# A change to a kernel

A Trainium2 kernel in raw Bass. Each change is traced through the code before it is run; then its result is given, and at the end why.

## The inputs

From the reference program:

~~~python
kernel_name = 'mk_conv_attn_hybrid_d2_conv_nhwc1024_r4_ac42e3'
~~~

The reference program's inputs, by name, type and shape:

~~~text
x: float32 [16, 16, 16, 256]
L0_conv_t: float32 [16]
L0_conv_weights1: float32 [16, 16, 16, 2]
L0_conv_ke_weights: float32 [4, 8, 32]
L0_conv_ke_bias: float32 [1, 1, 32]
L1_attn_W_q: float32 [256, 256]
L1_attn_W_k: float32 [256, 256]
L1_attn_W_v: float32 [256, 256]
L1_attn_W_o: float32 [256, 256]
L1_ffn_router_w: float32 [256, 8]
L1_ffn_w_fc: float32 [8, 256, 1024]
L1_ffn_w_proj: float32 [8, 1024, 256]
~~~

## The kernel

This version passes the check below. Parts that the changes do not touch are left out, as marked.

~~~python
from contextlib import ExitStack
import numpy as np
import concourse.bass as bass
from concourse import mybir
F32 = mybir.dt.float32
BF16 = mybir.dt.bfloat16
F32R = mybir.dt.float32r
I32 = mybir.dt.int32
ALU = mybir.AluOpType
ACT = mybir.ActivationFunctionType
AX_X = mybir.AxisListType.X
P = 128
B, HT, WI, D = 16, 16, 16, 256
TOK = B * HT * WI
SEQ = HT * WI
NT = TOK // P
DH = D // P
MODES = 16
# ... lines 19 to 25 left out
E, DFF = 8, 1024
FC = DFF // P
PICKS = 2
BATCHES = (0, 4), (4, 4), (8, 3), (11, 2), (13, 3)
BT = 2 * max(n for _, n in BATCHES)
KNOWN = 1
EARLY = sum(BATCHES[KNOWN])
# ... lines 33 to 35 left out
GS = 256
UNIT = GS // 2
UNITS = (TOK * PICKS - E) // UNIT + E
FULL = TOK * PICKS // GS
HALVES = UNITS - 2 * FULL
GROUPS = FULL + HALVES
assert HALVES >= E - 1
ROW_W, ROW_ID = D, D + E
ROW = D + E + 1
REGION = TOK + GS
LATE = 3
RESIDENT = E - LATE
AHEAD = 6
# ... lines 49 to 65 left out
CONV_PARTS = (NG * WI * 2, NG * WI * 2, 3 * MC, DH * MC, 2 * P, 2)
# ... lines 67 to 70 left out
def constants():
# ... lines 72 to 95 left out
    numbers = np.broadcast_to(np.arange(FULL)[None, :, None], (P, FULL, E))
# ... lines 97 to 101 left out
def hybrid_block(nc, x_tok_d, x_ch_d, time_in_d, conv_in_d, w_in_d, attn_in_d, w_ffn_d, c_ident_d, c_idft_d, c_fill_d,
                 c_ids_d, c_numbers_d, out_d, slots_d):
    with ExitStack() as ctx:
# ... lines 105 to 107 left out
        def place(area, name, shape, dt=F32):
            at = filled.setdefault(area, AREAS[area][0])
            size = -(-int(np.prod(shape[1:])) * 4 // 32) * 32
            assert at + size <= AREAS[area][1], (area, name)
            filled[area] = at + size
            return nc.alloc_sbuf_tensor_at(name, shape, dt, offset=start + at)
# ... lines 114 to 132 left out
        def tl(name, shape, dt=F32):
            return place("tail", name, shape, dt)
# ... lines 135 to 140 left out
        def sem(name):
            return ctx.enter_context(nc.semaphore(name))
# ... lines 143 to 145 left out
        table = place("always", "table", [P, 4, GROUPS], I32)
        order = place("always", "order", [P, E], I32)
# ... lines 148 to 152 left out
        mixr_w, mixi_w, masks, dft, group, bias = split(conv_in[:, :], CONV_PARTS)
# ... lines 154 to 189 left out
        ranks, regions = experts[:, 0:E], experts[:, E:2 * E]
# ... lines 191 to 204 left out
        rows = place("sent", "rows", [P, NT, ROW])
# ... lines 206 to 228 left out
        before = tl("before", [P, E * BT])
# ... lines 230 to 234 left out
        tail_f = tl("tail_f", [P, E])
        tail = place("always", "tail", [P, E], I32)
        numbers = place("always", "numbers", [P, FULL, E])
        carry_known = tl("carry_known", [P, E])
# ... lines 239 to 250 stand in the diff
        half_past = place("always", "half_past", [P, 3, HALVES, E])
        half_plan = place("always", "half_plan", [P, 5, HALVES])
        w_ffn = place("weights", "w_ffn", [P, E, DH * DFF + FC * D])
        h_low = [place("h_low", "h_lo0", [P, FC // 2, GS], F32R)]
# ... lines 255 to 267 left out
        ld_emb, ld_qkvo, ld_conv, ld_attn, ld_ident, ld_idft = (
            sem(n) for n in ("ld_emb", "ld_qkvo", "ld_conv", "ld_attn", "ld_ident", "ld_idft"))
        ld_x = [sem("ld_x_first"), sem("ld_x_rest")]
        ld_xc = [sem(f"ld_xc{c}") for c in range(CHUNKS)]
        emb_step, emb_ready, sin_ready, temb_mm, temb_step, temb_ready = (
            sem(n) for n in ("emb_step", "emb_ready", "sin_ready", "temb_mm", "temb_step", "temb_ready"))
        mix_built, wabs_step, wabs_ready, norm_mm, inv_step, inv_ready = (
            sem(n) for n in ("mix_built", "wabs_step", "wabs_ready", "norm_mm", "inv_step", "inv_ready"))
        qkvo_mm, qkvo_ready = sem("qkvo_mm"), sem("qkvo_ready")
        gn_raw, gn_stats, gn_mm, gn_sq, gn_var, gn_sd, gn_inv, gn_rs, gn_done, gn_done_dve = (
            sem(n) for n in ("gn_raw", "gn_stats", "gn_mm", "gn_sq", "gn_var", "gn_sd", "gn_inv", "gn_rs", "gn_done", "gn_done_dve"))
        dft_mm, z_ready, mix_mm, spec_ready = (sem(n) for n in ("dft_mm", "z_ready", "mix_mm", "spec_ready"))
        idft_step, idft_ready = sem("idft_step"), sem("idft_ready")
        spec_upper, idft_mm, x1_ready, xn_ready = (
            sem(n) for n in ("spec_upper", "idft_mm", "x1_ready", "xn_ready"))
        colsum_mm, route_w, vot_mm, vot_ready, ride_mm, ride_ready = (
            sem(n) for n in ("colsum_mm", "route_w", "vot_mm", "vot_ready", "ride_mm", "ride_ready"))
        stats_ready, mv_ready, var_ready, roots_ready, shift_ready = (
            sem(n) for n in ("stats_ready", "mv_ready", "var_ready", "roots_ready", "shift_ready"))
        t1_mm, xnt_ready, g_mm, gt_ready, v_mm, v_ready, s_mm = (
            sem(n) for n in ("t1_mm", "xnt_ready", "g_mm", "gt_ready", "v_mm", "v_ready", "s_mm"))
        mask_ready, nmax_ready, probs_ready, pt_mm, pt_ready, pv_mm, rinv_ready = (
            sem(n) for n in ("mask_ready", "nmax_ready", "probs_ready", "pt_mm", "pt_ready", "pv_mm", "rinv_ready"))
        x2_ready, xn2_ready, ride_read, logits_ready, gap_scaled = (
            sem(n) for n in ("x2_ready", "xn2_ready", "ride_read", "logits_ready", "gap_scaled"))
        power_ready = sem("power_ready")
        ld_route, ld_numbers, ids_ready, pick_step, ones_ready = (
            sem(n) for n in ("ld_route", "ld_numbers", "ids_ready", "pick_step", "ones_ready"))
        pool_passed, dve_passed, sp_passed, act_passed = (
            sem(n) for n in ("pool_passed", "dve_passed", "sp_passed", "act_passed"))
        top_step, gap_ready, ratio_ready, weights_ready, before_ready = (
            sem(n) for n in ("top_step", "gap_ready", "ratio_ready", "weights_ready", "before_ready"))
        where_mm, where_read, slot_step, slot_ready = (
            sem(n) for n in ("where_mm", "where_read", "slot_step", "slot_ready"))
        stored_first, stored_next, stored_last = sem("stored_first"), sem("stored_next"), sem("stored_last")
# ... lines 303 to 310 stand in the diff
            sem(n) for n in ("counts_mm", "plan_step", "plan_ready", "filled_up", "idle_stored"))
        ld_w = sem("ld_w")
        xg_loaded, xg_t_mm, x_hi_ready, x_lo_ready, meta_read, up_mm, gelu_done, h_hi_ready, h_ready = (
            sem(n) for n in ("xg_loaded", "xg_t_mm", "x_hi_ready", "x_lo_ready", "meta_read", "up_mm", "gelu_done", "h_hi_ready", "h_ready"))
        fc_hi_ready, fc_lo_ready, pj_hi_ready, down_mm, y_ready, id_ready, y_added = (
            sem(n) for n in ("fc_hi_ready", "fc_lo_ready", "pj_hi_ready", "down_mm", "y_ready", "id_ready", "y_added"))
        pj_lo_ready = [sem(f"pj_lo_ready{a}") for a in range(2)]
# ... lines 318 to 333 left out
        STORED_FIRST = 9
        def conv_rows_gone(eng):
            eng.wait_ge(stored_first, 16 * (STORED_FIRST + 1))
            eng.wait_ge(xn2_ready, 2 * STORED_FIRST)
        def slots_there(eng):
            eng.wait_ge(scattered_early, SENT * EARLY)
            eng.wait_ge(scattered_ending, SENT * (B - EARLY))
            eng.wait_ge(filled_up, 16 * E)
# ... lines 342 to 347 left out
        def planned(eng, g):
            if isinstance(g, int) and g == AHEAD:
                eng.wait_ge(plan_ready, 2)
            if isinstance(g, int) and g == FULL:
                eng.wait_ge(halves_ready, 1)
        def load_group(eng, g):
            n = parts_of(g)
            at_row = eng.value_load(table[0:1, 1, bass.ds(g, 1)], min_val=0, max_val=IDLE_ROW)
            eng.dma_start(xg[:, 0:n, :], slots_d[bass.ds(at_row, n * P)].rearrange("(s p) r -> p s r", p=P)).then_inc(xg_loaded, 16)
        SENT = 16 * 2 * PICKS
        def batch_at(last_and):
            return [j for j, (b, n) in enumerate(BATCHES) if b + n - 1 == last_and]
# ... lines 360 to 374 left out
        def relieved(g):
            return isinstance(g, int) and g < AHEAD
# ... lines 377 to 380 left out
        def g_on(g):
            return not isinstance(g, int) or 0 <= g < GROUPS
# ... lines 383 to 452 left out
        def _(pool):
# ... lines 454 to 490 left out
            def scatter(b, s, n):
# ... lines 492 to 496 left out
                nc.gpsimd.indirect_dma_start(
                    slots_d, bass.IndirectOffsetOnAxis(ap=slot[:, n, t:t + 1], axis=0), rows[:, t, :],
                    None).then_inc(scattered_early if b < EARLY else scattered_ending, 16)
# ... lines 500 to 513 left out
            nc.gpsimd.tensor_copy(rows[:, :, ROW_ID].bitcast(I32), ids[:, :]).then_inc(ids_ready, 1)
            pool.wait_ge(ids_ready, 1)
            run_attention(pool, pool_slot)
            def add(g):
# ... lines 518 to 520 left out
                pool.wait_ge(meta_read, g * 2 + 2)
# ... lines 522 to 530 left out
            def proj_lower(g, halves=range(2)):
                planned(pool, g)
                e = pool.value_load(table[0:1, 0, bass.ds(g, 1)], min_val=0, max_val=E - 1)
                for a in halves:
                    pool.wait_ge(pj_hi_ready, g * 2 + a + 1)
                    nc.gpsimd.tensor_tensor(
                        pj_lo[:, 4 * a:4 * a + 4, :],
                        w_ffn[:, bass.ds(e, 1), (2 + a) * DFF:(3 + a) * DFF].rearrange("p a (c d) -> p (a c) d", d=D),
                        pj_hi[:, 4 * a:4 * a + 4, :].bitcast(F32), ALU.subtract).then_inc(pj_lo_ready[a], 1)
# ... lines 540 to 546 stand in the diff
                    add(g - 1)
                scatter_some(4)
                assert g < AHEAD - 2 or not left
            proj_lower(AHEAD)
# ... lines 551 to 559 left out
        def _(act):
# ... lines 561 to 569 left out
            def normalised(c, tiles):
                act.wait_ge(gn_rs, c + 1)
                for n in tiles:
                    tile = gn_tile(c, n)
                    nc.scalar.activation(tile, tile, ACT.Identity, scale=grs[:, c, n:n + 1],
                                         bias=gnb[:, c, n:n + 1]).then_inc(gn_done, 1)
# ... lines 576 to 586 left out
            nc.scalar.activation(tpow[:, :], tabs[:, :], ACT.Exp, scale=-1.0).then_inc(exp_loaded, 1)
# ... lines 588 to 590 left out
            def copy(out, src, done, **kw):
                nc.scalar.activation(out, src, ACT.Copy, **kw).then_inc(done, 1)
# ... lines 593 to 612 left out
            def pick_ratio(j):
                act.wait_ge(gap_scaled, j + 1)
                if later(j):
                    act.wait_ge(weights_ready, j)
                t = tiles_in(j)
                nc.scalar.activation(ratio[:, 0:t], gap[:, 0:t], ACT.Exp).then_inc(ratio_ready, 1)
# ... lines 619 to 627 left out
            def upper_spec(p):
# ... lines 629 to 632 left out
                copy(spec_parts[MC:2 * MC, p % 2, :], this, spec_upper)
            def normalise(b, k, n, out, ready):
                act.wait_ge(shift_ready, k + 2)
                x_in = x[:, b * 2:b * 2 + 2, :]
# ... lines 637 to 647 stand in the diff
                    if later(k + 1):
                        act.wait_ge(t1_mm, k + 1)
# ... lines 650 to 655 stand in the diff
                    normed_in(k + 1)
                if on(k - 3):
# ... lines 658 to 676 stand in the diff
                e = expert_of(g)
                landed = act.value_load(table[0:1, 2, bass.ds(g, 1)], min_val=16, max_val=16 * E)
                if not isinstance(g, int) or g > 1:
                    act.wait_ge(up_mm, g * 4 - 4)
                act.wait_ge(ld_w, landed)
                for a in parts:
                    copy(fc_hi[par][:, a, :], w_ffn[:, bass.ds(e, 1), a * DFF:(a + 1) * DFF].rearrange("p a f -> p (a f)"),
                         fc_hi_ready)
            def proj_upper(g, a):
                e = expert_of(g)
                if later(g):
                    act.wait_ge(down_mm, g * 2 + a - 1)
                copy(pj_hi[:, 4 * a:4 * a + 4, :],
                     w_ffn[:, bass.ds(e, 1), (2 + a) * DFF:(3 + a) * DFF].rearrange("p a (c d) -> p (a c) d", d=D),
                     pj_hi_ready)
            def x_upper(g):
                act.wait_ge(xg_t_mm, g + 1)
                if later(g):
                    act.wait_ge(up_mm, g * 4)
                n = parts_of(g) * P
                copy(x_hi[:, :, 0:n], rows_bank(g)[:, :].rearrange("p (h n) -> p h n", h=DH)[:, :, 0:n], x_hi_ready)
            def gelu(g, c):
                act.wait_ge(up_mm, g * 4 + c + 1)
                h = hidden_in(g, c)
                nc.scalar.activation(h, h, ACT.Gelu).then_inc(gelu_done, 1)
            def outputs(g):
                act.wait_ge(down_mm, g * 2 + 2)
                if later(g):
                    act.wait_ge(y_added, added_before(g))
                n = parts_of(g)
                for s, bank in enumerate((psP, psO)[:n]):
                    nc.scalar.activation(y[:, s, :], bank[:, 0:D], ACT.Copy,
                                         scale=slot_w[:, bass.ds(g, 1), s]).then_inc(y_ready, 2 // n)
# ... lines 710 to 736 stand in the diff
                    proj_upper(g, 1)
                    gelu(g, 0)
                    outputs(g - 1)
                    gelu(g, 1)
# ... lines 741 to 746 left out
                else:
                    fc_upper(g + 1, 1 - par)
                    gelu(g, 0)
                    proj_upper(g, 1)
                    gelu(g, 1)
                    if g_on(g - 1):
# ... lines 753 to 768 stand in the diff
            copy(g_t[:, :, :], psT2[:, :], vot_ready)
            act.wait_ge(spec_ready, WI)
            upper_spec(0)
# ... lines 772 to 778 left out
        def _(dve):
# ... lines 780 to 785 left out
            def alone(s, value):
                dve.wait_ge(s, value)
                dve.sem_inc(dve_passed, 1)
# ... lines 789 to 805 left out
            def wabs_total():
                dve.wait_ge(wabs_ready, 1)
                v.tensor_reduce(wabs_sum[:, :], wabs[:, :].rearrange("p (g o) -> p o g", g=NG), AX_X, ALU.add).then_inc(wabs_summed, 1)
# ... lines 809 to 917 left out
            def shifts(k):
                first, end = norms_in(k)
                dve.wait_ge(roots_ready, k + 3)
                v.scalar_tensor_tensor(shift[:, k + 2, first:end], mv[:, first:end, 0], -1.0, roots[:, k + 2, first:end],
                                       ALU.mult, ALU.mult).then_inc(shift_ready, 1)
# ... lines 923 to 933 left out
            def logits_in(b):
                dve.wait_ge(ride_read, b + 1)
                at = 2 * (b - BATCHES[batch_of(b)][0])
                for s, bank in enumerate((psO, psT1)):
                    ins = v.scalar_tensor_tensor(logits[:, at + s, :], bank[:, D:D + E], rinv[:, s:s + 1], ride[:, s, :],
                                                 ALU.mult, ALU.add)
                ins.then_inc(logits_ready, 1)
            def pick(j, n):
                STEPS = 6, 5
                count = [0]
                t = tiles_in(j)
                every = slice(0, t)
                def then(ins):
                    count[0] += 1
                    ins.then_inc(top_step, 1)
                    dve.wait_ge(top_step, j * sum(STEPS) + sum(STEPS[:n]) + count[0])
# ... lines 950 to 965 left out
            def gap_scale(j):
                b, n = BATCHES[j]
                dve.wait_ge(gap_ready, j + 1)
                dve.wait_ge(roots_ready, b + n + 4)
                a = gap[:, 0:2 * n].rearrange("p (b s) -> p b s", s=2)
                v.tensor_tensor(a, a, roots[:, b + 4:b + n + 4, 0:2], ALU.mult).then_inc(gap_scaled, 1)
            def count_picks(j):
# ... lines 973 to 975 left out
                done = [3 * j]
                def then(ins):
                    done[0] += 1
                    ins.then_inc(before_ready, 1)
                    dve.wait_ge(before_ready, done[0])
# ... lines 981 to 996 left out
            def weigh(j):
                STEPS = 5
                count = [0]
                first, t = 2 * BATCHES[j][0], tiles_in(j)
                every = slice(0, t)
                def then(ins):
                    count[0] += 1
                    ins.then_inc(pick_step, 1)
                    dve.wait_ge(pick_step, j * STEPS + count[0])
# ... lines 1006 to 1016 left out
            def where_in(j):
# ... lines 1018 to 1020 left out
                v.tensor_tensor(where[:, 0:size].rearrange("p (e t) -> p e t", e=E),
                                counts_in(j).rearrange("p (e t) -> p e t", e=E),
                                regions.unsqueeze(2).broadcast_to([P, E, t]), ALU.add).then_inc(where_read, 1)
            def find_slots(j):
                first, t = 2 * BATCHES[j][0], tiles_in(j)
                size = E * t
                dve.wait_ge(where_read, j + 1)
                for n in range(PICKS):
                    v.tensor_tensor(part[:, n, 0:t], hot[:, n, 0:t], where[:, 0:size].rearrange("p (e t) -> p t e", e=E),
                                    ALU.mult).then_inc(slot_step, 1)
                dve.wait_ge(slot_step, j * 3 + 2)
                v.tensor_reduce(slot_f[:, :, 0:t], part[:, :, 0:t, :], AX_X, ALU.add).then_inc(slot_step, 1)
                dve.wait_ge(slot_step, j * 3 + 3)
                v.tensor_copy(slot[:, :, first:first + t], slot_f[:, :, 0:t]).then_inc(slot_ready, 1)
            def known_sum():
                t = tiles_in(KNOWN)
                dve.wait_ge(before_ready, 3 * KNOWN + 3)
                v.tensor_tensor(carry_known[:, :], before[:, 0:E * t].rearrange("p (e t) -> p e t", e=E)[:, :, t - 1],
                                picked[:, t - 1, :], ALU.add).then_inc(known_added, 1)
            def known_in():
                v.tensor_copy(known[:, :], psP[:, KNOWN_AT:KNOWN_AT + E]).then_inc(known_read, 1)
# ... lines 1042 to 1113 stand in the diff
                    dve.wait_ge(idft_mm, 2 * p - 2)
                this = spec[:, p * 2 * SEQ:(p + 1) * 2 * SEQ]
                v.tensor_tensor(spec_parts[2 * MC:, p % 2, :], this, spec_parts[0:MC, p % 2, :].bitcast(F32),
                                ALU.subtract).then_inc(spec_lower, 1)
            def dve_slot(k):
# ... lines 1119 to 1124 left out
                if on(k - 3) or on(k + 1):
                    shifts(k - 1)
                if on(k - 2):
                    alone(x2_ready, 2 * k - 2)
# ... lines 1129 to 1138 stand in the diff
                    pick(j, 1)
                    count_picks(j)
                    if j == KNOWN:
                        known_sum()
                if k == B - 1:
                    alone(spec_upper, B)
                    fc_lower(0, 0, expert_of(0), range(0, 1))
# ... lines 1146 to 1151 stand in the diff
                    conv_out(k + 2)
                    alone(x1_ready, k + 3)
                    statistics(k + 2, 2)
                if on(k + 2):
# ... lines 1156 to 1175 stand in the diff
            plan_steps = [0]
            def step(ins):
                plan_steps[0] += 1
                ins.then_inc(plan_step, 1)
                dve.wait_ge(plan_step, plan_steps[0])
            n_slots, n_groups, ends, ones, whole = (counts[:, n] for n in range(5))
            last = len(BATCHES) - 1
            def carry_out():
                t = tiles_in(last)
                dve.wait_ge(before_ready, 3 * last + 3)
# ... lines 1186 to 1192 left out
            off, jump = offset[:, 2], half_units[:, 0]
# ... lines 1194 to 1209 left out
            def plan_rows():
                dve.wait_ge(stored_last, 16)
                dve.wait_ge(xn2_ready, 2 * B)
                dve.sem_inc(dve_passed, 1)
                step(v.tensor_tensor(past[:, :, :], numbers[:, 0:REST, :], ends.unsqueeze(1).broadcast_to([P, REST, E]), ALU.is_ge))
                step(v.tensor_tensor(past_sum[:, :, :], past[:, :, :], jump.unsqueeze(1).broadcast_to([P, REST, E]), ALU.mult))
                step(v.tensor_reduce(plan[:, 0, :], past_sum[:, :, :], AX_X, ALU.add))
                step(v.scalar_tensor_tensor(plan[:, 0, :], numbers[:, 0:REST, 0], float(GS), plan[:, 0, :], ALU.mult, ALU.subtract))
# ... lines 1218 to 1229 stand in the diff
                step(v.scalar_tensor_tensor(plan[:, 3, :], plan[:, 2, :], float(LATE), plan[:, 3, :], ALU.add, ALU.add))
                step(v.tensor_copy(table[:, 0, AHEAD:FULL], plan[:, 3, :]))
                step(v.tensor_scalar(plan[:, 2, :], plan[:, 2, :], 16.0, 16.0, ALU.mult, ALU.add))
                v.tensor_copy(table[:, 2, AHEAD:FULL], plan[:, 2, :]).then_inc(plan_ready, 1)
# ... lines 1234 to 1262 left out
            def half_groups():
# ... lines 1264 to 1277 left out
                v.tensor_copy(table[:, 2, FULL:GROUPS], landed).then_inc(halves_ready, 1)
            def expert_of(g):
                return dve.value_load(table[0:1, 0, bass.ds(g, 1)], min_val=0, max_val=E - 1)
            def lower(out, whole, upper, done):
                v.tensor_tensor(out, whole, upper.bitcast(F32), ALU.subtract).then_inc(done, 1)
            def fc_lower(g, par, e, parts=range(DH)):
                for a in parts:
                    dve.wait_ge(fc_hi_ready, g * 2 + a + 1)
                    lower(fc_lo[par][:, a, :], w_ffn[:, bass.ds(e, 1), a * DFF:(a + 1) * DFF].rearrange("p a f -> p (a f)"),
                          fc_hi[par][:, a, :], fc_lo_ready)
# ... lines 1288 to 1291 left out
            def hidden(g, c):
                dve.wait_ge(gelu_done, g * 4 + c + 1)
                h, n = hidden_in(g, c), parts_of(g) * P
                if not relieved(g):
                    v.tensor_copy(h_hi[:, 2 * c:2 * c + 2, 0:n], h).then_inc(h_hi_ready, 1)
                dve.wait_ge(h_hi_ready, g * 4 + c + 1)
                lower(h_low[c // 2][:, c % 2 * 2:c % 2 * 2 + 2, 0:n], h, h_hi[:, 2 * c:2 * c + 2, 0:n], h_ready)
            def proj_lower(g):
                e = expert_of(g)
                dve.wait_ge(pj_hi_ready, g * 2 + 1)
                lower(pj_lo[:, 0:4, :], w_ffn[:, bass.ds(e, 1), 2 * DFF:3 * DFF].rearrange("p a (c d) -> p (a c) d", d=D),
                      pj_hi[:, 0:4, :], pj_lo_ready[0])
            def slot_meta(g):
                at = dve.value_load(table[0:1, 3, bass.ds(g, 1)], min_val=0, max_val=E - 1) + ROW_W
                n = parts_of(g)
                alone(xg_loaded, g * 16 + 16)
# ... lines 1308 to 1322 stand in the diff
                    carry_out()
                if g == 1:
                    alone(counts_mm, 1)
# ... lines 1326 to 1357 stand in the diff
                    if g_on(g + 1):
                        e = expert_of(g + 1)
                        fc_lower(g + 1, 1 - par, e, range(0, 1))
                        slot_meta(g + 1)
# ... lines 1362 to 1379 left out
            lower_spec(0)
            dve.wait_ge(ld_x[0], 16)
            run_attention(dve, dve_slot)
            shifts(B)
# ... lines 1384 to 1390 stand in the diff
            mm = nc.tensor.matmul
            pe.wait_ge(ld_emb, 16)
            pe.wait_ge(sin_ready, 1)
            mm(psT1[:, 0:HT], temb_rw[:, :], emb[:, :], start=True, stop=True)
# ... lines 1395 to 1491 left out
            def count_before(j):
# ... lines 1493 to 1496 left out
                pe.wait_ge(pt_ready, min(sum(BATCHES[j]) + 2, B))
# ... lines 1498 to 1514 left out
            def probs_t(b):
# ... lines 1516 to 1518 left out
                for j in batch_at(b - 3):
                    pe.wait_ge(where_read, j + 1)
                    if j == KNOWN:
                        pe.wait_ge(known_read, 1)
# ... lines 1523 to 1534 left out
            def count_known():
                pe.wait_ge(known_added, 1)
                mm(psP[:, KNOWN_AT:KNOWN_AT + E], counting[:, 1, :], carry_known[:, :], start=True, stop=True).then_inc(known_mm, 1)
            def pe_slot(k):
                if on(k):
# ... lines 1540 to 1545 stand in the diff
                if k == B:
                    up(0, 0, range(1, 2))
                if on(k + 2):
                    idft_of(k + 2)
                if k == -2:
                    riders()
                if on(k + 1):
# ... lines 1553 to 1560 stand in the diff
                    count_before(j)
                    if j == KNOWN:
                        count_known()
            def riders():
# ... lines 1565 to 1576 left out
            def x_transposes(g):
# ... lines 1578 to 1653 left out
def laid_out(i):
# ... lines 1655 to 1660 left out
    def rows(a):
# ... lines 1662 to 1670 left out
    bias = np.broadcast_to(kb[None, :, None, :], (4, MODES, 2, 2)).reshape(P, 2)
# ... lines 1672 to 1699 left out
~~~

## The check

Each version is built for the chip and then run in the instruction-level simulator with its race detector on. The run must end, and the outputs must be finite and agree with the reference within bounds. A version can fail by a data race, a semaphore race, a deadlock, NaN or inf, wrong values, a read of memory that it has not written, or a refusal by the build. The simulator fills memory that was never written with NaN and refuses most reads of bytes that still belong to an earlier tile.

## Change 1, to the kernel above

~~~diff
--- before.py
+++ after.py
@@ -239,12 +239,15 @@
         known, known_key, rank_of = (tl(n, [P, E]) for n in ("known", "known_key", "rank_of"))
         versus, placed, chosen = (tl(n, [P, E, E]) for n in ("versus", "placed", "chosen"))
         first_units = tl("first_units", [P, 4, RESIDENT])
-        first_past, first_sum = (tl(n, [P, AHEAD, RESIDENT]) for n in ("first_past", "first_sum"))
-        first_plan = tl("first_plan", [P, 4, AHEAD])
+        first_past = tl("first_past", [P, AHEAD, RESIDENT])
+        first_sum = tl("first_sum", [P, 2, AHEAD, RESIDENT])
+        first_at = tl("first_at", [P, AHEAD])
+        first_plan = tl("first_plan", [P, 2, AHEAD])
         counts = place("always", "counts", [P, 5, E])
         expert_at = place("always", "expert_at", [P, E])
         region_at = place("always", "region_at", [P, E])
-        expert_step = place("always", "expert_step", [P, E])
+        steps_at = place("always", "steps_at", [P, 2, E])
+        expert_step = steps_at[:, 1]
         done = place("always", "done", [P, E])
         offset = place("always", "offset", [P, 3, E + 1])
         half_units = place("always", "half_units", [P, 4, E])
@@ -303,8 +306,8 @@
         scattered_early, scattered_ending = sem("scattered_early"), sem("scattered_ending")
         spec_lower = sem("spec_lower")
         wabs_summed, exp_loaded = sem("wabs_summed"), sem("exp_loaded")
-        known_added, known_mm, known_read, known_step, order_ready, first_step, first_ready = (
-            sem(n) for n in ("known_added", "known_mm", "known_read", "known_step", "order_ready", "first_step", "first_ready"))
+        known_added, known_mm, known_read, known_step, order_ready, first_step, first_ready, sorted_ready, located, row_ready = (
+            sem(n) for n in ("known_added", "known_mm", "known_read", "known_step", "order_ready", "first_step", "first_ready", "sorted_ready", "located", "row_ready"))
         carry_ready = sem("carry_ready")
         half_step, halves_ready = sem("half_step"), sem("halves_ready")
         counts_mm, plan_step, plan_ready, filled_up, idle_stored = (
@@ -540,7 +543,7 @@
             pool_slot(B + 1)
             scatter_some(2)
             conv_rows_gone(pool)
-            pool.wait_ge(first_ready, 1)
+            pool.wait_ge(first_ready, 4)
             for g in range(AHEAD):
                 proj_lower(g, range(1, 2))
                 if g > 0:
@@ -637,11 +640,24 @@
                 for s in range(2):
                     nc.scalar.activation(out[:, s, 0:D], x_in[:, s, :], ACT.Identity, scale=roots[:, k + 1, n + s:n + s + 1],
                                          bias=shift[:, k + 1, n + s:n + s + 1]).then_inc(ready, 1)
+            def first_table():
+                act.wait_ge(located, 1)
+                copy(table[:, 0, 0:AHEAD], first_at[:, :], first_ready, bias=float(LATE))
+                copy(table[:, 2, 0:AHEAD], first_at[:, :], first_ready, scale=16.0, bias=16.0)
+                act.wait_ge(row_ready, 1)
+                act.wait_ge(order_ready, 2)
+                nc.scalar.activation(table[:, 1, 0:AHEAD], first_plan[:, 0, :], ACT.Identity,
+                                     bias=region_at[:, 0:1]).then_inc(first_ready, 1)
+                nc.scalar.activation(table[:, 3, 0:AHEAD], first_plan[:, 1, :], ACT.Identity,
+                                     bias=expert_at[:, 0:1]).then_inc(first_ready, 1)
             def act_slot(k):
+                if k == B:
+                    x_upper(0)
                 if on(k - 1):
                     softmax(k - 1)
-                for j in batch_at(k - 4):
-                    pick_ratio(j)
+                if k < B:
+                    for j in batch_at(k - 4):
+                        pick_ratio(j)
                 if on(k):
                     keys_in(k)
                 if on(k + 1):
@@ -650,6 +666,17 @@
                     normalise(k + 1, k, 2, xn, xn_ready)
                 if on(k - 1):
                     probs_out(k - 1)
+                if k == B:
+                    act.wait_ge(stored_first, 16 * (STORED_FIRST + 1))
+                    proj_upper(0, 0)
+                    gelu(0, 0)
+                    act.wait_ge(stored_next, 16 * (B - 1 - STORED_FIRST))
+                    cast(0, 0)
+                if k == B - 2:
+                    act.wait_ge(first_ready, 4)
+                    act.wait_ge(scattered_early, SENT * EARLY)
+                    act.sem_inc(act_passed, 1)
+                    load_group(act, 0)
                 if on(k):
                     values(k)
                 if on(k + 1):
@@ -658,19 +685,17 @@
                     normalise(k - 3, k, 0, rows[:, 2 * k - 6:2 * k - 4, :], xn2_ready)
                 if k % 2 == 0 and on(k + 4):
                     upper_spec(k // 2 + 2)
+                if k == EARLY + 4:
+                    act.wait_ge(sorted_ready, 1)
+                    copy(order[:, :], expert_at[:, :], order_ready)
+                    copy(region_at[:, :], expert_at[:, :], order_ready, scale=float(REGION))
+                if k == EARLY + 5:
+                    first_table()
                 if k == B - 2:
-                    act.wait_ge(first_ready, 1)
-                    act.wait_ge(scattered_early, SENT * EARLY)
-                    act.sem_inc(act_passed, 1)
-                    load_group(act, 0)
                     act.wait_ge(spec_lower, B // 2)
                     fc_upper(0, 0, range(0, 1))
                 if k == B - 1:
                     fc_upper(0, 0, range(1, DH))
-                    x_upper(0)
-                if k == B:
-                    act.wait_ge(stored_first, 16 * (STORED_FIRST + 1))
-                    proj_upper(0, 0)
             def expert_of(g):
                 return act.value_load(table[0:1, 0, bass.ds(g, 1)], min_val=0, max_val=E - 1)
             def fc_upper(g, par, parts=range(DH)):
@@ -710,27 +735,33 @@
             def cast(g, c):
                 act.wait_ge(gelu_done, g * 4 + c + 1)
                 copy(h_hi[:, 2 * c:2 * c + 2, :], hidden_in(g, c), h_hi_ready)
+            def load_planned(g):
+                planned(act, g)
+                if isinstance(g, int) and g == AHEAD:
+                    slots_there(act)
+                    act.wait_ge(idle_stored, 16)
+                act.wait_ge(meta_read, g * 2)
+                act.sem_inc(act_passed, 1)
+                load_group(act, g)
             def act_group(g, par):
                 if relieved(g):
                     proj_upper(g, 1)
+                    if g == 0:
+                        pick_ratio(len(BATCHES) - 2)
                     if g == 1:
                         pick_ratio(len(BATCHES) - 1)
-                    gelu(g, 0)
-                    if g == 0:
-                        act.wait_ge(stored_next, 16 * (B - 1 - STORED_FIRST))
-                    cast(g, 0)
-                    if g_on(g - 1):
-                        outputs(g - 1)
-                    if g == 0:
-                        normalise(B - 2, B + 1, 0, rows[:, 2 * B - 4:2 * B - 2, :], xn2_ready)
-                    gelu(g, 1)
-                    cast(g, 1)
-                    fc_upper(g + 1, 1 - par, range(0, 1))
-                    gelu(g, 2)
-                    cast(g, 2)
-                    fc_upper(g + 1, 1 - par, range(1, DH))
-                    gelu(g, 3)
-                    cast(g, 3)
+                    for c in range(FC // 2):
+                        if g > 0 or c > 0:
+                            gelu(g, c)
+                            cast(g, c)
+                        if g == 0 and c == 0:
+                            normalise(B - 2, B + 1, 0, rows[:, 2 * B - 4:2 * B - 2, :], xn2_ready)
+                        if g_on(g - 1) and c == 0:
+                            outputs(g - 1)
+                        if g + 1 == AHEAD and c == 1:
+                            load_planned(g + 1)
+                    x_upper(g + 1)
+                    fc_upper(g + 1, 1 - par)
                     if g == 0:
                         normalise(B - 1, B + 2, 0, rows[:, 2 * B - 2:2 * B, :], xn2_ready)
                 elif is_half(g):
@@ -753,16 +784,10 @@
                         outputs(g - 1)
                     gelu(g, 2)
                     gelu(g, 3)
-                if g_on(g + 1):
+                if g_on(g + 1) and not relieved(g):
                     x_upper(g + 1)
-                if g_on(g + 2):
-                    planned(act, g + 2)
-                    if isinstance(g, int) and g + 2 == AHEAD:
-                        slots_there(act)
-                        act.wait_ge(idle_stored, 16)
-                    act.wait_ge(meta_read, g * 2 + 4)
-                    act.sem_inc(act_passed, 1)
-                    load_group(act, g + 2)
+                if g_on(g + 2) and not (isinstance(g, int) and g + 2 == AHEAD):
+                    load_planned(g + 2)
                 if g_on(g + 1):
                     proj_upper(g + 1, 0)
             act.wait_ge(vot_mm, 1)
@@ -1042,72 +1067,59 @@
             numbers_e = numbers[:, 0:E, 0]
             def over_experts(a):
                 return a.unsqueeze(1).broadcast_to([P, E, E])
+            count = [0]
+            def known_then(ins):
+                count[0] += 1
+                ins.then_inc(known_step, 1)
+                dve.wait_ge(known_step, count[0])
             def order_experts():
-                count = [0]
-                def then(ins):
-                    count[0] += 1
-                    ins.then_inc(known_step, 1)
-                    dve.wait_ge(known_step, count[0])
                 dve.wait_ge(known_read, 1)
                 dve.wait_ge(ld_numbers, 16)
-                then(v.scalar_tensor_tensor(known_key[:, :], known[:, :], float(E), ranks, ALU.mult, ALU.add))
-                then(v.tensor_tensor(versus[:, :, :], over_experts(known_key[:, :]),
-                                     known_key[:, :].unsqueeze(2).broadcast_to([P, E, E]), ALU.is_gt))
-                then(v.tensor_reduce(rank_of[:, :], versus[:, :, :], AX_X, ALU.add))
-                then(v.tensor_tensor(placed[:, :, :], numbers[:, 0:E, :], over_experts(rank_of[:, :]), ALU.is_equal))
-                then(v.tensor_tensor(chosen[:, :, :], placed[:, :, :], over_experts(numbers_e), ALU.mult))
-                then(v.tensor_reduce(expert_at[:, :], chosen[:, :, :], AX_X, ALU.add))
-                v.tensor_copy(order[:, :], expert_at[:, :]).then_inc(order_ready, 1)
-                then(v.tensor_scalar(region_at[:, :], expert_at[:, :], float(REGION), None, ALU.mult))
-                then(v.tensor_tensor(expert_step[:, 0:E - 1], expert_at[:, 1:E], expert_at[:, 0:E - 1], ALU.subtract))
-                then(v.tensor_tensor(chosen[:, :, :], placed[:, :, :], over_experts(known[:, :]), ALU.mult))
-                then(v.tensor_reduce(known_key[:, :], chosen[:, :, :], AX_X, ALU.add))
+                known_then(v.scalar_tensor_tensor(known_key[:, :], known[:, :], float(E), ranks, ALU.mult, ALU.add))
+                known_then(v.tensor_tensor(versus[:, :, :], over_experts(known_key[:, :]),
+                                           known_key[:, :].unsqueeze(2).broadcast_to([P, E, E]), ALU.is_gt))
+                known_then(v.tensor_reduce(rank_of[:, :], versus[:, :, :], AX_X, ALU.add))
+                known_then(v.tensor_tensor(placed[:, :, :], numbers[:, 0:E, :], over_experts(rank_of[:, :]), ALU.is_equal))
+                known_then(v.tensor_tensor(chosen[:, :, :], placed[:, :, :], over_experts(numbers_e), ALU.mult))
+                v.tensor_reduce(expert_at[:, :], chosen[:, :, :], AX_X, ALU.add).then_inc(sorted_ready, 1)
+            def order_counts():
+                dve.wait_ge(sorted_ready, 1)
+                known_then(v.tensor_tensor(chosen[:, :, :], placed[:, :, :], over_experts(known[:, :]), ALU.mult))
+                known_then(v.tensor_reduce(known_key[:, :], chosen[:, :, :], AX_X, ALU.add))
+                known_then(v.tensor_tensor(expert_step[:, 0:E - 1], expert_at[:, 1:E], expert_at[:, 0:E - 1], ALU.subtract))
             first_steps = [0]
             def first_then(ins):
                 first_steps[0] += 1
                 ins.then_inc(first_step, 1)
                 dve.wait_ge(first_step, first_steps[0])
             first_groups, first_whole, first_ends, first_one = (first_units[:, n] for n in range(4))
-            first_off, first_jump = offset[:, 0], offset[:, 1]
-            first_at, first_row, first_expert, first_tmp = (first_plan[:, n] for n in range(4))
             first_numbers = numbers[:, 0:AHEAD, 0]
-            def first_counts():
+            def first_ones():
                 v.memset(done[:, :], 0.0).then_inc(first_step, 1)
                 v.memset(first_one, 1.0).then_inc(first_step, 1)
                 first_steps[0] += 2
                 dve.wait_ge(first_step, first_steps[0])
+            def first_counts():
                 first_then(v.tensor_scalar(first_groups, known_key[:, 0:RESIDENT], 1.0 / GS, (0.5 - GS / 2) / GS, ALU.mult, ALU.add))
                 first_then(v.tensor_scalar(first_groups, first_groups, MAGIC, None, ALU.add))
                 first_then(v.tensor_scalar(first_groups, first_groups, MAGIC, None, ALU.subtract))
                 first_then(v.tensor_tensor_scan(first_whole, first_one, first_groups, 0.0, ALU.mult, ALU.add))
                 first_then(v.tensor_scalar(first_ends, first_whole, float(AHEAD), None, ALU.min))
-                first_then(v.tensor_copy(done[:, 0:1], first_ends[:, 0:1]))
-                first_then(v.tensor_tensor(done[:, 1:RESIDENT], first_ends[:, 1:RESIDENT], first_ends[:, 0:RESIDENT - 1], ALU.subtract))
                 first_then(v.tensor_tensor(first_past[:, :, :], numbers[:, 0:AHEAD, 0:RESIDENT],
                                            first_ends.unsqueeze(1).broadcast_to([P, AHEAD, RESIDENT]), ALU.is_ge))
-                first_then(v.tensor_reduce(first_at, first_past[:, :, :], AX_X, ALU.add))
-                first_then(v.tensor_scalar(first_tmp, first_at, float(LATE), None, ALU.add))
-                first_then(v.tensor_copy(table[:, 0, 0:AHEAD], first_tmp))
-                first_then(v.tensor_scalar(first_tmp, first_at, 16.0, 16.0, ALU.mult, ALU.add))
-                v.tensor_copy(table[:, 2, 0:AHEAD], first_tmp).then_inc(first_step, 1)
-                first_steps[0] += 1
+                v.tensor_reduce(first_at[:, :], first_past[:, :, :], AX_X, ALU.add).then_inc(located, 1)
             def first_rows():
                 some, n = slice(0, RESIDENT - 1), RESIDENT
-                first_then(v.tensor_scalar(first_off[:, 0:1], region_at[:, 0:1], -1.0, None, ALU.mult))
-                first_then(v.scalar_tensor_tensor(first_off[:, 1:n], first_ends[:, 0:n - 1], float(GS), region_at[:, 1:n],
-                                                  ALU.mult, ALU.subtract))
-                first_then(v.tensor_tensor(first_jump[:, some], first_off[:, 1:n], first_off[:, 0:n - 1], ALU.subtract))
-                first_then(v.tensor_tensor(first_sum[:, :, some], first_past[:, :, some],
-                                           first_jump[:, some].unsqueeze(1).broadcast_to([P, AHEAD, n - 1]), ALU.mult))
-                first_then(v.tensor_reduce(first_row, first_sum[:, :, some], AX_X, ALU.add))
-                first_then(v.scalar_tensor_tensor(first_row, first_numbers, float(GS), first_row, ALU.mult, ALU.subtract))
-                first_then(v.tensor_scalar(first_row, first_row, first_off[:, 0:1], None, ALU.subtract))
-                first_then(v.tensor_copy(table[:, 1, 0:AHEAD], first_row))
-                first_then(v.tensor_tensor(first_sum[:, :, some], first_past[:, :, some],
-                                           expert_step[:, some].unsqueeze(1).broadcast_to([P, AHEAD, n - 1]), ALU.mult))
-                first_then(v.tensor_reduce(first_expert, first_sum[:, :, some], AX_X, ALU.add))
-                first_then(v.tensor_scalar(first_expert, first_expert, expert_at[:, 0:1], None, ALU.add))
-                v.tensor_copy(table[:, 3, 0:AHEAD], first_expert).then_inc(first_ready, 1)
+                jump = steps_at[:, 0, some]
+                first_then(v.tensor_copy(done[:, 0:1], first_ends[:, 0:1]))
+                first_then(v.tensor_tensor(done[:, 1:n], first_ends[:, 1:n], first_ends[:, 0:n - 1], ALU.subtract))
+                first_then(v.tensor_scalar(jump, expert_step[:, some], float(REGION), None, ALU.mult))
+                first_then(v.scalar_tensor_tensor(jump, done[:, some], -float(GS), jump, ALU.mult, ALU.add))
+                first_then(v.tensor_tensor(first_sum[:, :, :, some], first_past[:, :, some].unsqueeze(1).broadcast_to([P, 2, AHEAD, n - 1]),
+                                           steps_at[:, :, some].unsqueeze(2).broadcast_to([P, 2, AHEAD, n - 1]), ALU.mult))
+                first_then(v.tensor_reduce(first_plan[:, :, :], first_sum[:, :, :, some], AX_X, ALU.add))
+                v.scalar_tensor_tensor(first_plan[:, 0, :], first_numbers, float(GS), first_plan[:, 0, :],
+                                       ALU.mult, ALU.add).then_inc(row_ready, 1)
             def lower_spec(p):
                 dve.wait_ge(spec_upper, 2 * p + 2)
                 if p > 1:
@@ -1129,10 +1141,11 @@
                     statistics(k - 2, 0)
                 if not on(k + 2) and on(k - 2):
                     variances(k)
-                for j in batch_at(k - 4):
-                    gap_scale(j)
-                    find_slots(j)
-                    weigh(j)
+                if k < B:
+                    for j in batch_at(k - 4):
+                        gap_scale(j)
+                        find_slots(j)
+                        weigh(j)
                 for j in batch_at(k - 2):
                     pick(j, 0)
                 for j in batch_at(k - 3):
@@ -1146,6 +1159,13 @@
                 if on(k - 1):
                     sums_inverse(k - 1)
                     ride_in(k - 1)
+                if k == EARLY + 4:
+                    order_experts()
+                if k == EARLY + 5:
+                    order_counts()
+                    first_counts()
+                if k == B:
+                    proj_lower(0)
                 if (k + 2) * 2 == NT // 4:
                     dve.wait_ge(ld_x[1], 16)
                 if on(k + 2):
@@ -1156,20 +1176,20 @@
                     variances(k)
                 if on(k - 1):
                     attn_out(k - 1)
+                if k == EARLY + 5:
+                    first_rows()
+                if k == B - 1:
+                    fc_lower(0, 0, expert_of(0), range(1, DH))
+                    slot_meta(0)
                 if on(k):
                     highest(k)
                 if on(k - 1):
                     logits_in(k - 1)
                 if k % 2 == 0 and on(k + 4):
                     lower_spec(k // 2 + 2)
-                if k == sum(BATCHES[KNOWN]) + 4:
-                    order_experts()
-                if k == sum(BATCHES[KNOWN]) + 5:
-                    first_counts()
-                    first_rows()
+                if k == EARLY + 2:
+                    first_ones()
                 if k == B - 1:
-                    fc_lower(0, 0, expert_of(0), range(1, DH))
-                    slot_meta(0)
                     conv_rows_gone(dve)
                     dve.sem_inc(dve_passed, 1)
                     x_lower(0)
@@ -1218,12 +1238,13 @@
                 step(v.tensor_scalar(plan[:, 0, :], plan[:, 0, :], off[:, 0:1], None, ALU.subtract))
                 step(v.tensor_scalar(plan[:, 0, :], plan[:, 0, :], float(IDLE_ROW), None, ALU.min))
                 step(v.tensor_copy(table[:, 1, AHEAD:FULL], plan[:, 0, :]))
-            def plan_weights():
+            def plan_experts():
                 step(v.tensor_tensor(past_sum[:, :, 0:E - 1], past[:, :, 0:E - 1],
                                      expert_step[:, 0:E - 1].unsqueeze(1).broadcast_to([P, REST, E - 1]), ALU.mult))
                 step(v.tensor_reduce(plan[:, 1, :], past_sum[:, :, 0:E - 1], AX_X, ALU.add))
                 step(v.tensor_scalar(plan[:, 1, :], plan[:, 1, :], expert_at[:, 0:1], None, ALU.add))
                 step(v.tensor_copy(table[:, 3, AHEAD:FULL], plan[:, 1, :]))
+            def plan_weights():
                 step(v.tensor_reduce(plan[:, 2, :], past[:, :, :], AX_X, ALU.add))
                 step(v.tensor_scalar(plan[:, 2, :], plan[:, 2, :], float(E - 1), None, ALU.min))
                 step(v.tensor_scalar(plan[:, 3, :], plan[:, 2, :], float(RESIDENT), float(-E), ALU.is_ge, ALU.mult))
@@ -1308,15 +1329,12 @@
                 v.tensor_copy(slot_w[:, bass.ds(g, 1), 0:n].rearrange("p a s -> p s a"), xg[:, 0:n, bass.ds(at, 1)]).then_inc(meta_read, 1)
                 v.tensor_copy(slot_id[:, bass.ds(g, 1), 0:n].rearrange("p a s -> p s a"),
                               xg[:, 0:n, ROW_ID:ROW_ID + 1].bitcast(I32)).then_inc(meta_read, 1)
-            def tail_early(g):
+            def tail_of(g):
                 if g == 0:
+                    gap_scale(last - 1)
+                    find_slots(last - 1)
+                    weigh(last - 1)
                     pick(last, 0)
-                if g == 1:
-                    weigh(last)
-                if g == 4:
-                    half_groups()
-            def tail_ending(g):
-                if g == 0:
                     pick(last, 1)
                     gap_scale(last)
                     count_picks(last)
@@ -1326,32 +1344,33 @@
                     where_in(last)
                     find_slots(last)
                     counts_out()
+                    weigh(last)
                 if g == 2:
                     plan_ends()
+                if g == 3:
                     plan_rows()
-                if g == 3:
+                    plan_experts()
+                if g == 4:
                     plan_weights()
                     half_counts()
+                if g == 5:
+                    half_groups()
             def dve_group(g, par):
                 if relieved(g):
-                    proj_lower(g)
-                    hidden(g, 0)
-                    hidden(g, 1)
-                    e = expert_of(g + 1) if g + 1 < AHEAD else None
-                    if e is None:
-                        planned(dve, g + 1)
-                        e = expert_of(g + 1)
-                    fc_lower(g + 1, 1 - par, e, range(0, 1))
+                    if g > 0:
+                        proj_lower(g)
+                    for c in range(FC // 2):
+                        if g == 0 and c == 2:
+                            alone(stored_next, 16 * (B - 1 - STORED_FIRST))
+                            alone(xn2_ready, 2 * B - 2)
+                        hidden(g, c)
+                        if g == 0 and c == 0:
+                            shifts(B + 1)
+                    planned(dve, g + 1)
                     slot_meta(g + 1)
-                    tail_early(g)
-                    if g == 0:
-                        alone(stored_next, 16 * (B - 1 - STORED_FIRST))
-                        alone(xn2_ready, 2 * B - 2)
-                    hidden(g, 2)
-                    hidden(g, 3)
                     x_lower(g + 1)
-                    fc_lower(g + 1, 1 - par, e, range(1, DH))
-                    tail_ending(g)
+                    fc_lower(g + 1, 1 - par, expert_of(g + 1))
+                    tail_of(g)
                 elif is_half(g):
                     hidden(g, 0)
                     hidden(g, 1)
@@ -1384,7 +1403,6 @@
             alone(x2_ready, 2 * B)
             statistics(B - 1, 0)
             variances(B + 1)
-            shifts(B + 1)
             run_groups(dve, dve_group)
         @block.tensor
         def _(pe):
@@ -1540,6 +1558,7 @@
                     query_keys(k)
                     values(k)
                 if k == B:
+                    x_transposes(0)
                     up(0, 0, range(0, 1))
                 if on(k - 1):
                     probs_t(k - 1)
@@ -1553,8 +1572,6 @@
                     transposes(k + 1)
                 if on(k - 1):
                     attend(k - 1)
-                if k == B - 1:
-                    x_transposes(0)
                 if on(k):
                     scores(k)
                 for j in batch_at(k - 3):
~~~

### Trace

1. Hunks in order.
   - Tail buffers: `first_sum` becomes [P,2,AHEAD,RESIDENT], `first_at` is split off, `first_plan` shrinks, and `steps_at` [P,2,E] holds `expert_step` as row 1.
   - Semaphores `sorted_ready`, `located`, `row_ready` are added.
   - Pool waits `first_ready` 4.
   - ACT gains `first_table`. `x_upper(0)` moves to the start of slot B. `pick_ratio` in slots is limited to `k < B`. `proj_upper(0, 0)`, `gelu(0, 0)`, `cast(0, 0)` move into the middle of slot B, and `load_group(act, 0)` moves up in slot B-2.
   - ACT slots 12 and 13 write `order`, `region_at`, `table`.
   - `act_group` is reordered, with `load_planned`, and `pick_ratio(len(BATCHES) - 2)` lands in group 0.
   - DVE: `order_experts`, `order_counts`, `first_counts`, `first_rows` are rewritten. The `gap_scale`, `find_slots` and `weigh` calls at `k - 4` are limited to `k < B`. `proj_lower(0)` goes to slot B, and `fc_lower`, `slot_meta` move up in slot B-1.
   - `plan_experts` is split off. `tail_early` and `tail_ending` merge into `tail_of`, and `shifts(B+1)` moves into group 0.
   - PE: `x_transposes(0)` moves from slot B-1 to slot B.

2. Constants. BATCHES end at b = 3, 7, 10, 12, 15. EARLY = 8, so EARLY+4 = 12 and EARLY+5 = 13. B = 16, LATE = 3, RESIDENT = 5, AHEAD = 6, FC//2 = 4, and `last` = 4.

3. Are the new table writes complete? ACT writes rows 0 and 2 from `first_at` after `located`, and rows 1 and 3 after `row_ready` and `order_ready` 2. That makes four increments of `first_ready`, all by ACT; pool and ACT itself wait for 4. Values stay integers: row = 256·number − 256·Σdone + REGION·Σsteps + `region_at[0]`, at most about 30464 plus a row offset, exact in fp32. Row 0 is `first_at` + 3 and row 2 is 16·`first_at` + 16, the same values as before. Each `first_plan` row is added to a [P,1] bias by an Identity activation, a form that `normalised` already uses. The arithmetic agrees with the old one.

4. Does DVE read `table` early? `fc_lower(0, 0, expert_of(0), range(0, 1))` in slot 15 loads a register from table row 0, now written by ACT in slot 13. `alone(spec_upper, B)` does not order that, since `upper_spec(7)` runs in slot 10. ACT's softmax(13) of slot 14 is queued after the writes, and DVE's slot 14 takes `sums_inverse(13)`, whose waits are in lines left out. The Trainium skill's PSUM page describes ScalarE's queue as strict FIFO. The order looks present, though the closing wait is not printed.

5. Can slots 12 and 13 block? ACT's slot 12 waits `sorted_ready`, raised by DVE's `order_experts` in the middle of its slot 12. ACT's slot 13 waits `located` and `row_ready`, raised in DVE's slot 13 after `attn_out(12)`. That needs ACT's `probs_out(12)`, which stands earlier in ACT's slot 13. No cycle forms there.

6. Can `x_transposes(0)` moved to PE slot 16 block? DVE's `x_lower(0)` at the end of slot 15 needs x_hi from ACT's `x_upper(0)` at the start of slot 16, which waits `xg_t_mm` 1 from the start of PE's slot 16. DVE's `highest(15)` precedes `x_lower(0)`, so softmax(15) has its maximum. The chain PE, ACT, DVE, PE `up` then goes forward. `rows_bank` is left out, so bank overlap is not judged.

7. Does `cast(0, 0)` before `normalise(13, ...)` of slot 16 overwrite x of b = 13? Formerly it followed. It is gated by `stored_next` 96, and the placement of `h_hi` is left out. The question stays open, and step 8 matters more.

8. Batch j = 3 (ends at b = 12). The old slot k = 16 ran `gap_scale(3)` on DVE and `pick_ratio(3)` on ACT, as `batch_at(12)`. Both are now under `if k < B`, so slot 16 skips them. The slots leave j = 0 at k = 7, j = 1 at k = 11, j = 2 at k = 14: three increments of `gap_scaled`.
   - ACT group 0 issues `proj_upper(g, 1)`, then `if g == 0: pick_ratio(len(BATCHES) - 2)`, which is `pick_ratio(3)`. Its first line is `act.wait_ge(gap_scaled, j + 1)`, value 4.
   - The fourth increment comes from `gap_scale(last - 1)`, the first line of `tail_of(0)`. Is it reached without ACT?

9. DVE group 0 by hand. `relieved(0)` is true, and `proj_lower` is skipped for g = 0.
   - c = 0: `hidden(0, 0)` waits `gelu_done` 1 and `h_hi_ready` 1. Both are met by ACT's slot B (`gelu(0, 0)`, `cast(0, 0)`). `shifts(B + 1)` follows.
   - c = 1: `hidden(0, 1)` starts with `dve.wait_ge(gelu_done, g * 4 + c + 1)`, value 2.
   - The second increment of `gelu_done` is `gelu(0, 1)`, issued at c = 1 of ACT's loop `for c in range(FC // 2)`, after `pick_ratio(3)` in ACT's program.
   - `tail_of(g)` is the last call in DVE's branch, after hidden 0 to 3, `slot_meta(1)`, `x_lower(1)` and `fc_lower(1, ...)`.
   So ACT waits for `gap_scaled` 4 from DVE's tail, and DVE waits for `gelu_done` 2 from ACT behind that wait.

10. Could another increment free it? Printed code raises `gap_scaled` only in `gap_scale`. Its calls are the slot loop, `gap_scale(last - 1)` and `gap_scale(last)`, the last two both in `tail_of(0)`. Between `run_attention` and `run_groups`, DVE has `shifts(B)`, `alone(x2_ready, 2 * B)`, `statistics(B - 1, 0)` and `variances(B + 1)`, none of which raises it. `gelu_done` comes only from `gelu` on ACT. A wait on ACT's sequencer holds all later ACT instructions, so nothing passes it.

11. Does `pick_ratio(len(BATCHES) - 1)` at g = 1 have the same fault? `gap_scale(4)` is in DVE's group 0 and ACT's wait for 5 is in group 1, so that pair runs in the right direction. The cycle belongs to j = 3 alone.

12. Other places, briefly. `load_planned(6)` in ACT group 5 waits `plan_ready` 2, from DVE groups 3 and 4, and `meta_read` 12, from `slot_meta(5)` in DVE group 4; both are earlier. `half_groups` in group 5 precedes FULL.

13. Weighing. The cycle in steps 8 to 10 holds on every schedule and data value. The open questions of steps 4, 6 and 7 concern ordering or overlap that unseen lines decide. Forecast: the run should stop in group 0, with ACT on `gap_scaled` 4 and DVE on `gelu_done` 2.

Verdict before the run: it deadlocks (chance of passing: 3 in 100).

### Result

The version deadlocked.

~~~text
DeadlockException: Deadlock detected!
simulate(): machine quiescent with 29 timeline(s) still parked — deadlock:
  core 0 I-2180: parked on SemWait { wait: SyncWait { sync_type: semaphore, id: 175, ant_name: Some("gap_scaled"), wait_mode: sem_ge_imm, wait_value: Some(4), wait_reg: None }, receive_overhead_ns: 4 }
  core 0 I-332: parked on SemWait { wait: SyncWait { sync_type: semaphore, id: 218, ant_name: Some("plan_ready"), wait_mode: sem_ge_imm, wait_value: Some(2), wait_reg: None }, receive_overhead_ns: 0 }
  core 0 I-5264: parked on SemWait { wait: SyncWait { sync_type: semaphore, id: 228, ant_name: Some("gelu_done"), wait_mode: sem_ge_imm, wait_value: Some(2), wait_reg: None }, receive_overhead_ns: 11 }
  core 0 I-7587: parked on SemWait { wait: SyncWait { sync_type: semaphore, id: 230, ant_name: Some("h_ready"), wait_mode: sem_ge_imm, wait_value: Some(2), wait_reg: None }, receive_overhead_ns: 29 }
  core 0 I-901: parked on SemWait { wait: SyncWait { s
~~~

## Trying a fix

Steps 8 to 10 found it: I-2180 is ACT's `pick_ratio(3)` on `gap_scaled` 4, I-5264 DVE's `hidden(0, 1)` on `gelu_done` 2. `gap_scale(last - 1)` must precede that wait; placing it there keeps the deferral. Step 11 clears `pick_ratio(4)`. The message is cut after I-901.

~~~diff
--- before.py
+++ after.py
@@ -1332,5 +1332,4 @@
             def tail_of(g):
                 if g == 0:
-                    gap_scale(last - 1)
                     find_slots(last - 1)
                     weigh(last - 1)
@@ -1366,4 +1365,5 @@
                         hidden(g, c)
                         if g == 0 and c == 0:
+                            gap_scale(last - 1)
                             shifts(B + 1)
                     planned(dve, g + 1)
~~~

`hidden(0, 0)` needs only ACT's slot B, so the fourth `gap_scaled` now comes before DVE waits for `gelu_done` 2. `gap_scale(3)` needs `roots_ready` 17, already awaited by `shifts(14)` in slot 15. `find_slots(3)` and `weigh(3)` stay ahead of `pick(4, 0)`, so `gap` is safe. The remaining risk is later: Pool's scatters wait for batch 3 slots from DVE's tail, and the left-out PE order or a hidden race in groups 0 to 6 could still fail. Chance of passing: 69 in 100.

The patched version passed the check.

The pass confirms that the cycle is gone and that it hid no second fault which this check finds; the patched version was not run on a chip. The patch cures the fault and gives up only the place of `gap_scale(3)` in `tail_of`. "Pool's scatters wait for batch 3 slots" and "`gap` is safe" are guesses at left-out lines, in `scatter` and `pick`. That `gap_scale(last - 1)` "must precede that wait" is too strong. On the printed lines, ACT's `pick_ratio(3)` placed after `fc_upper(g + 1, 1 - par)` in group 0 would break the same cycle; that was not run.

## Why change 1 failed

The deciding rule is in the code: a wait cannot be met by an increment that itself depends on that wait. Before the change, both halves of batch 3's exchange stood in slot 16, ahead of the groups. A chip would hang too; the Trainium skill's hang guide names unsatisfiable waits, and its PSUM page calls ScalarE's queue strict FIFO.

The trace in hindsight. The forecast was right. Steps 8 to 10 decided it, naming both waits with the values that the message prints.

Step 12 is false in "`plan_ready` 2, from DVE groups 3 and 4". Group 3 calls `plan_rows` and `plan_experts`, printed in full, and these raise only `plan_step` and, in `plan_rows`, `dve_passed`. The one printed increment of `plan_ready` is in `plan_weights`, in group 4; the other is in left-out lines. Step 5 is false in placing `located` after `attn_out(12)`: `first_counts` raises it before that call, and only `row_ready` comes after it. Step 1 is false in listing `steps_at` among the tail buffers: the diff places it in `"always"`. The verdict rested on none of these.

The result settles whether step 6 blocks: DVE's wait for the second `gelu_done` means that the first increment came, so the moved `x_transposes(0)` did not block. Steps 4 and 7, and the bank overlap in step 6, rested on left-out lines. The patched version keeps those orders and shows no fault in the simulator, which settles nothing for a chip.

To carry over. When either call of a producer–consumer pair moves, list what the producer's engine must wait for before reaching it. Then check that none of it depends, directly or through other engines, on an instruction behind the consumer's wait.
